# A change to a kernel

A Trainium2 kernel in Tile for eight cores. Each change is traced through the code before it is run; then its result is given, and at the end why.

## The inputs

From the reference program:

~~~python
kernel_name = 'mk_vit_tower_d1_tok_img768_r4_cad461'
~~~

The reference program's inputs, by name, type and shape, before any split over the cores:

~~~text
x: bfloat16 [64, 3, 96, 96]
L0_tok_ln1_g: bfloat16 [768]
L0_tok_ln1_b: bfloat16 [768]
L0_tok_W_lin: bfloat16 [768, 192]
L0_tok_b_lin: bfloat16 [192]
L0_tok_ln2_g: bfloat16 [192]
L0_tok_ln2_b: bfloat16 [192]
L0_tok_pos_embedding: bfloat16 [1, 37, 192]
L0_tok_cls_token: bfloat16 [1, 1, 192]
L0_attn_Wq: bfloat16 [192, 512]
L0_attn_Wk: bfloat16 [192, 512]
L0_attn_Wv: bfloat16 [192, 768]
L0_attn_Wrk: bfloat16 [32, 512]
L0_attn_r_w_bias: bfloat16 [8, 64]
L0_attn_r_r_bias: bfloat16 [8, 64]
L0_attn_Wo: bfloat16 [768, 192]
L0_attn_bo: bfloat16 [192]
L0_ffn_Wg: bfloat16 [192, 8]
L0_ffn_W1: bfloat16 [8, 192, 768]
L0_ffn_b1: bfloat16 [8, 768]
L0_ffn_W2: bfloat16 [8, 768, 192]
L0_ffn_b2: bfloat16 [8, 192]
~~~

## The kernel

This version passes the check below. Parts that the changes do not touch are left out, as marked.

~~~python
import numpy as np
import concourse.bass as bass
from concourse import mybir
f32 = mybir.dt.float32
bf16 = mybir.dt.bfloat16
u32 = mybir.dt.uint32
i32 = mybir.dt.int32
f16 = mybir.dt.float16
Act = mybir.ActivationFunctionType
Alu = mybir.AluOpType
AX = mybir.AxisListType
NB, T, D = 8, 37, 192
NT = NB * T
GRP = [(0, 3), (3, 3), (6, 2)]
CAP = int(1.25 * 64 * T * 2 / 8)
NREL = 2 * T - 1
ND = 2
NS = 8 - ND
def input_shard_spec():
    return {"x": (("core_a", "core_b", "hbm"), None, None, None)}
def _consts():
    import ml_dtypes
# ... lines 23 to 36 left out
    pos = np.arange(-T + 1, T, dtype=np.float32)
    pr = np.exp(np.log(T + 1) / 16).astype(np.float32)
# ... lines 39 to 48 left out
def kernel(tc, ins, outs):
# ... lines 50 to 55 left out
    RP = 8 * NREL
    rd = nc.dram_tensor("rel_scratch", [4, 128, RP], bf16)
    hd = nc.dram_tensor("h2_scratch", [NT, D], f32)
    nc.scalar.preload_act_table_set("natural_log_exp_and_others")
    from contextlib import ExitStack
    with ExitStack() as es:
        cp = es.enter_context(tc.sbuf_pool(name="cp", bufs=1))
        wk = es.enter_context(tc.sbuf_pool(name="wk", bufs=2))
        sm = es.enter_context(tc.sbuf_pool(name="sm", bufs=3))
# ... lines 65 to 70 left out
        def pmid(shape, dt, name):
            return pm_.tile(shape, dt, name=name)
        def persist(shape, dt, name):
            return cp.tile(shape, dt, name=name)
        def mmt(shape, name, dt=f32):
            return pp.tile(shape, dt, name=name, tag="mm", bufs=7)
        XN = [pa.tile([48, 1536], bf16, name=f"xn{c}") for c in range(3)]
        XW = [pa.tile([48, 6, 256], bf16, name=f"xw{c}") for c in range(3)]
        Wf = pa.tile([128, 2, 3, D], bf16, name="wlin")
# ... lines 80 to 82 left out
        ROWS = persist([42, D], bf16, "rows")
# ... lines 84 to 86 left out
        Wo = pmid([96, 8, D], bf16, "wo")
# ... lines 88 to 94 left out
        def xload(c, eng):
            base = x[0:1]
            eng.dma_start(out=XN[c][:], in_=bass.AP(base.tensor, base.offset + c * 9216, [[27648, NB], [1536, 6], [1, 1536]]))
# ... lines 98 to 119 left out
        ones = persist([128, 128], bf16, "ones")
        nc.vector.memset(ones[:], 1.0)
        wz = persist([128, 512], bf16, "wz")
# ... lines 123 to 125 left out
        XT = pa.tile([128, 6, NB, T], bf16, name="xtok")
        X2 = pa.tile([128, 6, NB, T], bf16, name="xsq")
        hnT = [pmid([96, 2, nb, 64], bf16, f"hnT{g}") for g, (b0, nb) in enumerate(GRP)]
        Q2 = [pmid([128, 4, nb, 64], bf16, f"q2{g}") for g, (b0, nb) in enumerate(GRP)]
        KZ = [pmid([128, 4, nb, 2, T], bf16, f"kz{g}") for g, (b0, nb) in enumerate(GRP)]
        rkZ = pmid([128, 4, 2, NREL], bf16, "rkz")
        RK = [pmid([128, 8, T], bf16, f"rk{j}") for j in range(4)]
        PP = [pmid([128, 8, 64], bf16, f"pp{j}") for j in range(4)]
        PL = persist([128, 3, 9], f32, "pl")
        xT = persist([97, 2, NT], bf16, "xT")
        GW = pa.tile([128, 6, D + 1], bf16, name="gw")
        nc.vector.memset(XT[:, :, :, 0:1], 0.0)
        nc.vector.memset(X2[:, :, :, 0:1], 0.0)
        pwarm = pp.tile([128, 512], f32, name="warm", tag="warm", bufs=1)
# ... lines 140 to 176 left out
        identf = persist([128, 128], f32, "identf")
# ... lines 178 to 182 left out
        WgF = persist([96, 2, 8], f32, "wgf")
# ... lines 184 to 192 left out
        tri = [persist([128, NT], bf16, f"tri{g}") for g in range(3)]
# ... lines 194 to 196 left out
        def rstd_of(var_ap, n, tag):
            l = sm.tile([128, 1], f32, name=f"ln_{tag}")
            nc.scalar.activation(l[:n], var_ap, Act.Ln, bias=epst[:n])
            yield
            r = sm.tile([128, 1], f32, name=f"rs_{tag}")
            ei = nc.scalar.activation(r[:n], l[:n], Act.Exp, scale=-0.5)
            if tag == "l4":
                e1s.append(ei)
            return r
        def heat(op, k=1):
            for _ in range(k):
                mm = nc.tensor.matmul(pwarm[:], lhsT=ones[:], rhs=wz[:], start=True, stop=True)
                tc.add_manual_dep(mm.ins, op.ins.name, mybir.DependencyInfo(mybir.DependencyClass.Sync, mybir.DependencyReason.DATA), reason="clock")
        def lnstats(src, n, tag):
            st = sm.tile([128, 6], f32, name=f"bs_{tag}")
            (heat if tag != 'l4' else (lambda o: None))(nc.vector.bn_stats(out=st[:n], in_=src))
            mv = sm.tile([128, 2], f32, name=f"mv_{tag}")
            yield
            nc.vector.bn_aggr(out=mv[:n], in_=st[:n])
            yield
            r = yield from rstd_of(mv[:n, 1:2], n, tag)
            return mv, r
# ... lines 219 to 221 left out
        V = [pmid([128, 768], bf16, f"v{j}") for j in range(4)]
        OT = [pmid([96, 8, nb * T], bf16, f"ot{g}") for g, (b0, nb) in enumerate(GRP)]
        RS = [pmid([128, 8, NREL], bf16, f"rs{j}") for j in range(4)]
# ... lines 225 to 227 left out
        PB = persist([111, D], f32, "pb")
        g2 = persist([111, D], f32, "g2")
        bo = persist([111, D], f32, "bo")
        def img(b):
            return (0, b) if b < 3 else (1, b - 3) if b < 6 else (2, b - 6)
        e1s, tanhs = [], []
        def after(a, b):
            tc.add_manual_dep(a.ins, b.ins.name, mybir.DependencyInfo(mybir.DependencyClass.NoSync, mybir.DependencyReason.DATA), reason="order")
        def drive(gens):
            gens = list(gens)
            while gens:
                nxt = []
                for gen in gens:
                    try:
                        next(gen)
                        nxt.append(gen)
                    except StopIteration:
                        pass
                gens = nxt
        def delayed(gen, k):
            for _ in range(k):
                yield
            yield from gen
        def tables():
            ps = mmt([128, 4, NREL], "ps_rk")
            for m in range(4):
                nc.tensor.matmul(ps[:, m], lhsT=Wrk[:, m * 128:(m + 1) * 128], rhs=peb, start=True, stop=True)
            for c in range(2):
                nc.scalar.copy(rkZ[c * 64:c * 64 + 64, :, c, :], ps[c * 64:c * 64 + 64])
        def rows_s():
            ps = mmt([111, D], "ps_s")
            for j in range(6):
                nc.tensor.matmul(ps[:], lhsT=ones[:, 0:111], rhs=GW[:, j, 0:D], start=(j == 0), stop=(j == 5))
            nc.scalar.copy(s_bc[:], ps[:])
        def rows_c():
            ps = mmt([111, D], "ps_c")
            nc.tensor.matmul(ps[:], lhsT=sel[3], rhs=ROWS[:], start=True, stop=False)
            for j in range(6):
                nc.tensor.matmul(ps[:], lhsT=Bl[:, j % 2, j // 2:j // 2 + 1].broadcast_to([128, 111]), rhs=Wf[:, j % 2, j // 2], start=False, stop=(j == 5))
            nc.scalar.copy(c_bc[:], ps[:])
        def rows_b():
            for i, dst in enumerate((PB, g2, bo)):
                ps = mmt([111, D], "ps_row")
                nc.tensor.matmul(ps[:], lhsT=sel[i], rhs=ROWS[:], start=True, stop=True)
                nc.scalar.copy(dst[:], ps[:])
        def tok(g):
# ... lines 274 to 283 left out
            s1 = sm.tile([128, 1], f32, name="s1")
            nc.vector.tensor_scalar(out=s1[:n], in0=ps[:n, D:D + 1], scalar1=-1.0 / 768, scalar2=None, op0=Alu.mult)
            yield
            mq = sm.tile([128, 1], f32, name="mq1")
            nc.vector.tensor_tensor(out=mq[:n], in0=s1[:n], in1=s1[:n], op=Alu.mult)
            yield
            vr = sm.tile([128, 1], f32, name="vr1")
# ... lines 291 to 294 left out
            nm = sm.tile([128, 1], f32, name="nm1")
            nc.vector.tensor_tensor(out=nm[:n], in0=s1[:n], in1=rs[:n], op=Alu.mult)
            yield
            t1 = wk.tile([111, D], f32, name="t1", bufs=3)
            heat(nc.vector.scalar_tensor_tensor(out=t1[:n], in0=s_bc[:n], scalar=nm[:n], in1=c_bc[:n], op0=Alu.mult, op1=Alu.add))
            yield
            y = wk.tile([111, D], f32, name="y", bufs=3)
# ... lines 302 to 304 left out
            yn = wk.tile([111, D], f32, name="yn")
# ... lines 306 to 311 left out
            hn = wk.tile([111, D], bf16, name="hn")
            nb_ = sm.tile([128, 1], f32, name="nb_")
# ... lines 314 to 321 left out
        def q_(g):
            b0, nb = GRP[g]
            n = nb * T
            ps = mmt([128, 4, n], "ps_q")
            for m in range(4):
                for k in range(2):
                    nc.tensor.matmul(ps[:, m], lhsT=Wq[:, k, m * 128:(m + 1) * 128], rhs=hnT[g][:, k, :, 0:T], start=(k == 0), stop=(k == 1))
            nc.vector.scalar_tensor_tensor(out=Q2[g][:, :, :, 0:T].rearrange("p m b t -> p (m b) t"), in0=ps[:].rearrange("p m (b t) -> p (m b) t", t=T), scalar=0.125, in1=rbf[:, 1, :].unsqueeze(2).broadcast_to([128, 4, n]), op0=Alu.mult, op1=Alu.add)
        def k_(g):
            b0, nb = GRP[g]
            n = nb * T
            ps = mmt([128, 4, n], "ps_k")
            for m in range(4):
                for k in range(2):
                    nc.tensor.matmul(ps[:, m], lhsT=Wk[:, k, m * 128:(m + 1) * 128], rhs=hnT[g][:, k, :, 0:T], start=(k == 0), stop=(k == 1))
            nc.scalar.copy(KZ[g][0:64, :, :, 0, :].rearrange("p m b t -> p (m b) t"), ps[0:64].rearrange("p m (b t) -> p (m b) t", t=T))
            nc.vector.tensor_copy(KZ[g][64:128, :, :, 1, :].rearrange("p m b t -> p (m b) t"), ps[64:128].rearrange("p m (b t) -> p (m b) t", t=T))
        def v_(j):
            hs2 = wk.tile([96, 2, 2, 64], bf16, name="hs2", bufs=4)
# ... lines 341 to 366 left out
        def rel_back(j):
            for i in range(2):
                base = rd[j]
                sk = bass.AP(base.tensor, base.offset + 64 * i * RP + T - 1, [[RP - 1, T], [NREL, 8], [1, T]])
                last = nc.sync.dma_start(out=RK[j][64 * i:64 * i + T], in_=sk)
            return last
        def attn(j):
            S = mmt([128, 8, T], "S")
            for i in range(2):
                r = slice(64 * i, 64 * i + 64)
                g, bi = img(2 * j + i)
                for m in range(4):
                    o = S[r, 2 * m:2 * m + 2, :]
                    nc.tensor.matmul(o, lhsT=Q2[g][:, m, bi, :], rhs=KZ[g][:, m, bi], start=(m == 0), stop=False, skip_group_check=True)
                    nc.tensor.matmul(o, lhsT=dB[:, m:m + 1].broadcast_to([128, 64]), rhs=KZ[g][:, m, bi], start=False, stop=False, skip_group_check=True)
                nc.tensor.matmul(S[r], lhsT=identb[:, r], rhs=RK[j][:], start=False, stop=True, skip_group_check=True)
            yield
            mx = sm.tile([128, 8], f32, name="mx")
            nc.vector.tensor_reduce(out=mx[:], in_=S[:], axis=AX.X, op=Alu.max)
            yield
            sd = wk.tile([128, 8, T], f32, name="sd")
            nc.vector.tensor_tensor(out=sd[:], in0=S[:], in1=mx[:].unsqueeze(2).broadcast_to([128, 8, T]), op=Alu.subtract)
            ex = wk.tile([128, 8, T], f32, name="ex")
            nc.scalar.activation(ex[:], sd[:], Act.Exp)
            yield
            su = sm.tile([128, 8], f32, name="su")
            nc.vector.tensor_reduce(out=su[:], in_=ex[:], axis=AX.X, op=Alu.add)
            ri = sm.tile([128, 8], f32, name="ri")
            nc.vector.reciprocal(ri[:], su[:])
            nc.gpsimd.tensor_tensor(out=PP[j][:, :, 0:T], in0=ex[:], in1=ri[:].unsqueeze(2).broadcast_to([128, 8, T]), op=Alu.mult)
            yield
            yield
            pt = mmt([128, 8, 64], "ptp", bf16)
            for i in range(2):
                r = slice(64 * i, 64 * i + 64)
                for hh in range(8):
                    nc.tensor.transpose(pt[r, hh, :], PP[j][r, hh, :], identb[r, r])
            PT = wk.tile([128, 8, T], bf16, name="PT")
            nc.scalar.copy(PT[:], pt[:, :, 0:T])
            yield
            for i in range(2):
                po = mmt([96, 8, T], f"po{i}")
                for hh in range(8):
                    nc.tensor.matmul(po[:, hh], lhsT=V[j][64 * i:64 * i + T, hh * 96:(hh + 1) * 96], rhs=PT[64 * i:64 * i + T, hh, :], start=True, stop=True)
                g, bi = img(2 * j + i)
                dst = OT[g][:, :, bi * T:(bi + 1) * T]
                if i == 0:
                    nc.vector.tensor_copy(dst, po[:])
                else:
                    nc.scalar.copy(dst, po[:])
        def wo(g):
            b0, nb = GRP[g]
            n = nb * T
            tsl = slice(b0 * T, b0 * T + n)
            ps = mmt([111, D], "ps_wo")
            for hh in range(8):
                nc.tensor.matmul(ps[:n], lhsT=OT[g][:, hh, :], rhs=Wo[:, hh], start=(hh == 0), stop=(hh == 7))
            yield
            nc.vector.tensor_tensor(out=h2[g][:n], in0=ps[:n], in1=hb[g][:n], op=Alu.add)
            nc.sync.dma_start(out=hd[tsl, :], in_=h2[g][:n])
            yield
            mv, rs = yield from lnstats(h2[g][:n], n, "l4")
            xf = wk.tile([111, D], f32, name="xf")
            nc.vector.tensor_scalar(out=xf[:n], in0=h2[g][:n], scalar1=mv[:n, 0:1], scalar2=rs[:n], op0=Alu.subtract, op1=Alu.mult)
            yield
            pt = mmt([96, 2, 128], "ps_xT")
            for k in range(2):
                nc.tensor.transpose(pt[:, k, 0:n], xf[:n, k * 96:(k + 1) * 96], identf[:n, :n])
            xTf = wk.tile([96, 2, 111], f32, name="xTf")
            nc.vector.tensor_copy(xTf[:, :, 0:n], pt[:, :, 0:n])
            nc.scalar.copy(xT[0:96, :, tsl], pt[:, :, 0:n])
            yield
            pg = mmt([111, 8], "ps_g")
            for k in range(2):
                nc.tensor.matmul(pg[:n], lhsT=xTf[:, k, 0:n], rhs=WgF[:, k], start=(k == 0), stop=(k == 1))
            yield
            m8 = sm.tile([128, 8], f32, name="m8")
            nc.vector.max(out=m8[:n], in_=pg[:n])
            yield
            i8 = sm.tile([128, 8], u32, name="i8")
            nc.vector.max_index(out=i8[:n], in_max=m8[:n], in_values=pg[:n])
            df = sm.tile([128, 1], f32, name="df")
            nc.vector.tensor_tensor(out=df[:n], in0=m8[:n, 1:2], in1=m8[:n, 0:1], op=Alu.subtract)
            th = sm.tile([128, 1], f32, name="th")
            tanhs.append(nc.scalar.activation(th[:n], df[:n], Act.Tanh, scale=0.5))
            yield
            i8f = sm.tile([128, 2], f32, name="i8f")
            nc.vector.tensor_copy(i8f[:n], i8[:n, 0:2])
            yield
            o1 = sm.tile([128, 8], f32, name="o1")
            nc.vector.tensor_scalar(out=o1[:n], in0=iota[:n, 0:8], scalar1=i8f[:n, 0:1], scalar2=None, op0=Alu.is_equal)
            o2 = sm.tile([128, 8], f32, name="o2")
            nc.vector.tensor_scalar(out=o2[:n], in0=iota[:n, 0:8], scalar1=i8f[:n, 1:2], scalar2=None, op0=Alu.is_equal)
            yield
            mk = sm.tile([128, 8], bf16, name="mk")
            nc.vector.tensor_tensor(out=mk[:n], in0=o1[:n], in1=o2[:n], op=Alu.add)
            Mk.append(mk)
            w0 = sm.tile([128, 1], f32, name="w0")
            nc.gpsimd.tensor_scalar(out=w0[:n], in0=th[:n], scalar1=-0.5, scalar2=0.5, op0=Alu.mult, op1=Alu.add)
            nc.gpsimd.tensor_scalar(out=PL[:n, g, 8:9], in0=w0[:n], scalar1=0.75, scalar2=None, op0=Alu.subtract)
            nc.gpsimd.tensor_tensor(out=PL[:n, g, 0:8], in0=o1[:n], in1=o2[:n], op=Alu.add)
            nc.gpsimd.tensor_copy(xb[g][:n], xf[:n])
            post.append((n, th, w0, o1, o2))
        xb = [persist([111, D], bf16, f"xb{g}") for g in range(3)]
        Mk, PM = [], []
        post = []
        rows_c()
        rows_b()
# ... lines 475 to 477 left out
        drive([delayed(toks[0], 0), delayed(toks[1], 2), delayed(toks[2], 4)])
        pa_cm.__exit__(None, None, None)
        tables()
        q_(0)
# ... lines 482 to 491 left out
        for e in range(4):
            dw = nc.sync.dma_start(out=W2[e][:].rearrange("p e k r n -> p (e k) (r n)"), in_=ins["L0_ffn_W2"][2 * e:2 * e + 2].rearrange("e (k p r) n -> p (e k) (r n)", p=128, r=2))
            after(dw, last)
        after(nc.sync.dma_start(out=b2[:], in_=ins["L0_ffn_b2"][:, :]), dw)
        for j in range(4):
            v_(j)
        drive([delayed(attn(j), j) for j in range(4)])
        iota1 = persist([128, 128], f16, "iota1")
        nc.gpsimd.tensor_scalar(out=iota1[:], in0=iota[:, 0:128], scalar1=1.0, scalar2=None, op0=Alu.add)
        xgT = persist([97, 2, NS * 128], bf16, "xgT")
        nc.gpsimd.memset(xgT[96:97], 1.0)
        S_ = [persist([111, NS, 128], bf16, f"S{g}") for g in range(3)]
        drive([delayed(wo(g), g) for g in range(3)])
        pp_cm.__exit__(None, None, None)
        pm_cm.__exit__(None, None, None)
        pb = es.enter_context(tc.sbuf_pool(name="pb", bufs=1, reuse_waits="tile"))
        G = persist([128, 8, 27], f32, "G")
        grp8 = [list(range(8))]
        with tc.collective(replica_groups=grp8, shared_outs=[G[:]], sems=1) as cc:
            (recv,) = cc.sems
            cc.remote_dma_broadcast_einops(G[:], PL[:].rearrange("p a b -> p (a b)"), remote_sem=recv, repeat="R p f -> S p R f")
            cc.wait_inc(recv, 16, acquire=[G[:]])
        pre = nc.scalar.preload_act_table_set("gelu_and_others")
        for i_ in e1s:
            after(pre, i_)
        for i_ in tanhs:
            after(i_, pre)
        pq = es.enter_context(tc.psum_pool(name="pq", bufs=1, reuse_waits="tile"))
        def pa_t(shape, name, dt=f32):
            return pq.tile(shape, dt, name=name, tag="a", bufs=4)
        def ph_t(name):
            return pq.tile([128, 2, 512], f32, name=name, tag="ph", bufs=2)
        Hd = [pb.tile([128, 6, NT], bf16, name=f"hd{e}") for e in range(ND)]
        Hs = [pb.tile([128, 6, 128], bf16, name=f"hs{e}") for e in range(NS)]
        OB = [persist([74, 2, D], bf16, f"ob{h}") for h in range(2)]
        OUTR = [pb.tile([74, 8, 2 * D], bf16, name=f"outr{h}") for h in range(2)]
        Y = [pb.tile([128, D], bf16, name=f"y{e}") for e in range(NS)]
        TT = pb.tile([128, NS, NT], bf16, name="tt")
        C = [pb.tile([128, NT], bf16, name=f"C{q}") for q in range(27)]
        Yd = [pb.tile([74, 4, D], f32, name=f"yd{e}") for e in range(ND)]
        h2P = pb.tile([74, 2, 2, D], f32, name="h2p")
        accP = pb.tile([74, 4, D], f32, name="accp")
        cs6 = [slice((m // 2) * 256 + m % 2, (m // 2) * 256 + 256, 2) for m in range(6)]
        BLK = [slice(148 * (b // 2) + b % 2, 148 * (b // 2) + 148, 2) for b in range(4)]
        nc.sync.dma_start(out=h2P[:].rearrange("p h x d -> p h (x d)"), in_=hd[:, :].rearrange("(h p x) d -> p h (x d)", h=2, x=2))
        PM = []
        for g, (b0, nb) in enumerate(GRP):
            n = nb * T
            tsl = slice(b0 * T, b0 * T + n)
            pos = pa_t([111, 8], "pos")
            for gg in range(g + 1):
                n2 = GRP[gg][1] * T
                nc.tensor.matmul(pos[:n], lhsT=tri[gg][:n2, tsl], rhs=Mk[gg][:n2], start=(gg == 0), stop=(gg == g))
            pm = sm.tile([128, 8], f32, name="pm")
            nc.vector.scalar_tensor_tensor(out=pm[:n], in0=pos[:n], scalar=1.0, in1=Mk[g][:n], op0=Alu.add, op1=Alu.mult)
            PM.append(pm)
            nc.vector.tensor_tensor(out=S_[g][:n], in0=iota1[:n].unsqueeze(1).broadcast_to([n, NS, 128]), in1=pm[:n, ND:8].unsqueeze(2).broadcast_to([n, NS, 128]), op=Alu.is_equal)
        pw = pa_t([128, NT], "pw")
        for g, (b0, nb) in enumerate(GRP):
            n = nb * T
            nc.tensor.transpose(pw[:, b0 * T:b0 * T + n], PL[:n, g, 8:9].broadcast_to([n, 128]), identf[:n, :n])
        OW = persist([128, NT], f32, "OW")
        nc.vector.tensor_copy(OW[:], pw[:])
        pc = pa_t([1, 8], "pc")
        for g in range(3):
            n = GRP[g][1] * T
            nc.tensor.matmul(pc[:], lhsT=ones[:n, 0:1], rhs=Mk[g][:n], start=(g == 0), stop=(g == 2))
        fl = persist([1, 8], i32, "fl")
        nc.vector.tensor_scalar(out=fl[:], in0=pc[:], scalar1=128.0, scalar2=None, op0=Alu.is_gt)
        NF = NS // 2
        fp = persist([1, NF], i32, "fp")
        nc.gpsimd.tensor_tensor(out=fp[:], in0=fl[:, ND:8:2], in1=fl[:, ND + 1:8:2], op=Alu.add)
        def up_d(e, c0, c1):
            for q in range(3):
                ph = ph_t("phd")
                for r in range(2):
                    nc.tensor.matmul(ph[:, r, c0:c1], lhsT=W1[:, e, 0, cs6[2 * q + r]], rhs=xT[:, 0, c0:c1], start=True, stop=False)
                    nc.tensor.matmul(ph[:, r, c0:c1], lhsT=W1[0:96, e, 1, cs6[2 * q + r]], rhs=xT[0:96, 1, c0:c1], start=False, stop=True)
                after(nc.scalar.activation(Hd[e][:, 2 * q:2 * q + 2, c0:c1], ph[:, :, c0:c1], Act.Gelu), pre)
        def w2(e, m):
            return W2[e // 2][:, e % 2, m // 2, m % 2]
        for e in range(ND):
            up_d(e, 0, 222)
        for e in range(ND):
            up_d(e, 222, NT)
        for e in range(ND):
            for b in range(4):
                py = pa_t([74, D], "pyd")
                for m in range(6):
                    nc.tensor.matmul(py[:], lhsT=Hd[e][:, m, BLK[b]], rhs=w2(e, m), start=(m == 0), stop=(m == 5))
                if b % 2:
                    nc.vector.tensor_copy(Yd[e][:, b], py[:])
                else:
                    nc.scalar.copy(Yd[e][:, b], py[:])
        W_ = NS * 128
        gx = [(k, c0, min(512, W_ - c0), pa_t([96, min(512, W_ - c0)], f"gx{k}")) for c0 in range(0, W_, 512) for k in range(2)]
        for g, (b0, nb) in enumerate(GRP):
            n = nb * T
            for k, c0, w, t in gx:
                nc.tensor.matmul(t[:], lhsT=xb[g][:n, k * 96:(k + 1) * 96], rhs=S_[g][:n, c0 // 128:(c0 + w) // 128].rearrange("p e s -> p (e s)"), start=(g == 0), stop=(g == 2))
        for k, c0, w, t in gx:
            if k == 0:
                nc.vector.tensor_copy(xgT[0:96, k, c0:c0 + w], t[:])
            else:
                nc.scalar.copy(xgT[0:96, k, c0:c0 + w], t[:])
        pgt = pa_t([8, NT], "pgt")
        for g, (b0, nb) in enumerate(GRP):
            n, th, w0, o1, o2 = post[g]
            w1 = sm.tile([128, 1], f32, name="w1")
            nc.gpsimd.tensor_scalar(out=w1[:n], in0=th[:n], scalar1=0.5, scalar2=0.5, op0=Alu.mult, op1=Alu.add)
            g1 = sm.tile([128, 8], f32, name="g1")
            nc.gpsimd.tensor_scalar(out=g1[:n], in0=o1[:n], scalar1=w0[:n], scalar2=None, op0=Alu.mult)
            g2_ = sm.tile([128, 8], f32, name="g2_")
            nc.gpsimd.tensor_scalar(out=g2_[:n], in0=o2[:n], scalar1=w1[:n], scalar2=None, op0=Alu.mult)
            gt = sm.tile([128, 8], f32, name="gt")
            nc.gpsimd.tensor_tensor(out=gt[:n], in0=g1[:n], in1=g2_[:n], op=Alu.add)
            nc.tensor.transpose(pgt[:, b0 * T:b0 * T + n], gt[:n], identf[:n, :n])
        gtT = persist([8, NT], f32, "gtT")
        nc.vector.tensor_copy(gtT[:], pgt[:])
        NA = 6
        NP = 6
        Mb = persist([128, 27, 8], bf16, "Mb")
        nc.gpsimd.tensor_copy(Mb[:, 24:27], PL[:, :, 0:8])
        Gv = G[:].rearrange("p r (a b) -> p r a b", b=9)
        Ga = persist([128, 8, 3], f32, "Ga")
        nc.vector.tensor_tensor(out=Ga[:], in0=Gv[:, :, :, 8], in1=delta[:].unsqueeze(2).broadcast_to([128, 8, 3]), op=Alu.add)
        nc.gpsimd.tensor_scalar(out=Mb[:, 0:NA].rearrange("p (r a) e -> p r a e", a=3), in0=Gv[:, 0:NA // 3, :, 0:8], scalar1=0.5, scalar2=None, op0=Alu.mult)
        nc.gpsimd.tensor_copy(Mb[:, NA:24].rearrange("p (r a) e -> p r a e", a=3), Gv[:, NA // 3:8, :, 0:8])
        hsum = persist([128, 8], f32, "hsum")
        nc.vector.tensor_reduce(out=hsum[:], in_=Mb[:, 0:NA].rearrange("p q e -> p e q"), axis=AX.X, op=Alu.add)
        hsb = persist([128, 8], bf16, "hsb")
        nc.gpsimd.tensor_copy(hsb[:], hsum[:])
        def cmp(eng, q):
            return eng.tensor_scalar(out=C[q][:], in0=OW[:], scalar1=Ga[:, q // 3, q % 3:q % 3 + 1], scalar2=None, op0=Alu.is_lt)
        for q in range(NA):
            after(nc.scalar.activation(C[q][:], OW[:], Act.Sign, scale=-1.0, bias=Ga[:, q // 3, q % 3:q % 3 + 1]), pre)
        for q in range(NA, NA + NP):
            cmp(nc.gpsimd, q)
        for q in range(NA + NP, 24):
            cmp(nc.vector, q)
        for g in range(3):
            c1 = wk.tile([128, NT], f32, name="c1")
            nc.vector.scalar_tensor_tensor(out=c1[:], in0=OW[:], scalar=PL[:, g, 8:9], in1=tri[g][:], op0=Alu.is_equal, op1=Alu.mult)
            nc.vector.scalar_tensor_tensor(out=C[24 + g][:], in0=OW[:], scalar=PL[:, g, 8:9], in1=c1[:], op0=Alu.is_lt, op1=Alu.add)
        for i in range(NS):
            e = ND + i
            ph = ph_t("ph")
            pv = ph[:].rearrange("p a b -> p (a b)").rearrange("p (m s) -> p m s", s=128)
            ss = slice(i * 128, i * 128 + 128)
            for m in range(6):
                lu = nc.tensor.matmul(pv[:, m], lhsT=W1[:, e, 0, cs6[m]], rhs=xgT[:, 0, ss], start=True, stop=False)
                lu = nc.tensor.matmul(pv[:, m], lhsT=W1[0:96, e, 1, cs6[m]], rhs=xgT[0:96, 1, ss], start=False, stop=True)
            after(nc.scalar.activation(Hs[i][:], pv[:, 0:6], Act.Gelu), pre)
        for c in range(NS // 3):
            pt = pa_t([128, 3, 298], "ptt", bf16)
            for i in range(3):
                for g, (b0, nb) in enumerate(GRP):
                    n = nb * T
                    nc.tensor.transpose(pt[:, i, g * 112:g * 112 + n], S_[g][:n, c * 3 + i, :], identb[:n, :n])
            cp_ = nc.vector.tensor_copy if c % 2 else nc.scalar.copy
            cp_(TT[:, c * 3:c * 3 + 3, 0:222].rearrange("p i (g t) -> p i g t", t=111), pt[:, :, 0:224].rearrange("p i (g t) -> p i g t", t=112)[:, :, :, 0:111])
            cp_(TT[:, c * 3:c * 3 + 3, 222:296], pt[:, :, 224:298])
        pr = pa_t([8, NT], "pr")
        for i, q in enumerate([24, 25, 26] + list(range(24))):
            mm = nc.tensor.matmul(pr[:], lhsT=Mb[:, q], rhs=C[q][:], start=(i == 0), stop=False)
            if i == 0:
                after(mm, lu)
        lr = nc.tensor.matmul(pr[:], lhsT=hsb[:], rhs=ones[:, 0:1].broadcast_to([128, NT]), start=False, stop=True)
        wkT = persist([8, NT], f32, "wkT")
        nc.vector.scalar_tensor_tensor(out=wkT[:], in0=pr[:], scalar=float(CAP), in1=gtT[:], op0=Alu.is_lt, op1=Alu.mult)
        wkTb = persist([8, NT], bf16, "wkTb")
        nc.gpsimd.tensor_copy(wkTb[:], wkT[:])
        pk = pa_t([111, 3, 8], "pkn")
        for g, (b0, nb) in enumerate(GRP):
            n = nb * T
            nc.tensor.transpose(pk[:n, g], wkT[:, b0 * T:b0 * T + n], identf[:8, :8])
        wkN = persist([111, 3, 8], bf16, "wkN")
        for g, n in ((0, 111), (2, 74)):
            nc.vector.tensor_copy(wkN[:n, g:max(g, 1) + 1], pk[:n, g:max(g, 1) + 1])
        pk = pa_t([74, 4, 8], "pkp")
        for b in range(4):
            nc.tensor.transpose(pk[:, b], wkT[:, BLK[b]], identf[:8, :8])
        wkP = persist([74, 4, 8], f32, "wkP")
        nc.vector.tensor_copy(wkP[:], pk[:])
        pws = pa_t([128, NS], "pws")
        for i in range(NS):
            for g in range(3):
                n = GRP[g][1] * T
                nc.tensor.matmul(pws[:, i:i + 1], lhsT=S_[g][:n, i, :], rhs=wkN[:n, g, ND + i:ND + i + 1], start=(g == 0), stop=(g == 2))
        ws = persist([128, NS], f32, "ws")
        nc.vector.tensor_copy(ws[:], pws[:])
        for i in range(NS):
            py = pa_t([128, D], "py")
            for m in range(6):
                mm = nc.tensor.matmul(py[:], lhsT=Hs[i][:, m, :], rhs=w2(ND + i, m), start=(m == 0), stop=(m == 5))
                after(mm, lr)
            if i % 2:
                nc.vector.tensor_scalar(out=Y[i][:], in0=py[:], scalar1=ws[:, i:i + 1], scalar2=None, op0=Alu.mult)
            else:
                nc.scalar.activation(Y[i][:], py[:], Act.Copy, scale=ws[:, i:i + 1])
        for b in range(4):
            nc.vector.scalar_tensor_tensor(out=accP[:, b], in0=Yd[0][:, b], scalar=wkP[:, b, 0:1], in1=h2P[:, b // 2, b % 2], op0=Alu.mult, op1=Alu.add)
            for e in range(1, ND):
                nc.vector.scalar_tensor_tensor(out=accP[:, b], in0=Yd[e][:, b], scalar=wkP[:, b, e:e + 1], in1=accP[:, b], op0=Alu.mult, op1=Alu.add)
        ENG = [mybir.EngineType.PE, mybir.EngineType.Activation, mybir.EngineType.Pool]
        Hf = pb.tile([128, 6, NT], bf16, name="hf")
        for f in range(NF):
            fv = nc.values_load(fp[0:1, f:f + 1], engines=ENG, min_val=0, max_val=2)
            with tc.If(fv > 0):
                pt8 = pa_t([8, NT], "pt8")
                for g, (b0, nb) in enumerate(GRP):
                    n = nb * T
                    ov = sm.tile([128, 8], f32, name="ov")
                    nc.gpsimd.tensor_scalar(out=ov[:n], in0=PM[g][:n], scalar1=128.0, scalar2=None, op0=Alu.is_gt)
                    nc.gpsimd.tensor_tensor(out=ov[:n], in0=ov[:n], in1=wkN[:n, g], op=Alu.mult)
                    nc.tensor.transpose(pt8[:, b0 * T:b0 * T + n], ov[:n], identf[:n, :n])
                oT = sm.tile([8, NT], f32, name="oT", bufs=1)
                nc.scalar.copy(oT[:], pt8[:])
                pq4 = pa_t([74, 4, 8], "pq4")
                for b in range(4):
                    nc.tensor.transpose(pq4[:, b], oT[:, BLK[b]], identf[:8, :8])
                oP = sm.tile([74, 4, 8], f32, name="oP", bufs=1)
                nc.scalar.copy(oP[:], pq4[:])
                for e in (ND + 2 * f, ND + 2 * f + 1):
                    ev = nc.values_load(fl[0:1, e:e + 1], engines=ENG, min_val=0, max_val=1)
                    with tc.If(ev > 0):
                        for m in range(6):
                            pf = pa_t([128, NT], "pf")
                            nc.tensor.matmul(pf[:], lhsT=W1[:, e, 0, cs6[m]], rhs=xT[:, 0, :], start=True, stop=False)
                            nc.tensor.matmul(pf[:], lhsT=W1[0:96, e, 1, cs6[m]], rhs=xT[0:96, 1, :], start=False, stop=True)
                            nc.scalar.activation(Hf[:, m, :], pf[:], Act.Gelu)
                        for b in range(4):
                            py = pa_t([74, D], "pyf")
                            for m in range(6):
                                nc.tensor.matmul(py[:], lhsT=Hf[:, m, BLK[b]], rhs=w2(e, m), start=(m == 0), stop=(m == 5))
                            yf = wk.tile([74, D], f32, name="yf")
                            nc.scalar.activation(yf[:], py[:], Act.Copy, scale=oP[:, b, e:e + 1])
                            nc.gpsimd.tensor_tensor(out=accP[:, b], in0=accP[:, b], in1=yf[:], op=Alu.add)
        po = [ph_t(f"po{h}") for h in range(2)]
        for b in range(4):
            nc.tensor.matmul(po[b // 2][:74, b % 2, 0:D], lhsT=wkTb[:, BLK[b]], rhs=b2[:], start=True, stop=False)
        for i in range(NS):
            for b in range(4):
                nc.tensor.matmul(po[b // 2][:74, b % 2, 0:D], lhsT=TT[:, i, BLK[b]], rhs=Y[i][:], start=False, stop=(i == NS - 1))
        of = out[:].rearrange("(r b) t d -> r (b t) d", r=8)
        for h in range(2):
            nc.vector.tensor_tensor(out=OB[h][:], in0=po[h][:74, :, 0:D], in1=accP[:, 2 * h:2 * h + 2], op=Alu.add)
            with tc.collective(replica_groups=grp8, shared_outs=[OUTR[h][:]], sems=1) as cc:
                (recv,) = cc.sems
                cc.remote_dma_broadcast_einops(OUTR[h][:], OB[h][:].rearrange("p x d -> p (x d)"), remote_sem=recv, repeat="R p f -> S p R f")
                cc.wait_inc(recv, 16, acquire=[OUTR[h][:]])
            nc.sync.dma_start(out=of[:, 148 * h:148 * h + 148].rearrange("r (p x) d -> p r (x d)", x=2), in_=OUTR[h][:])
~~~

## The check

Each version is built for the chip and then run in the instruction-level simulator with its race detector on. The run must end, and the outputs must be finite and agree with the reference within bounds. A version can fail by a data race, a semaphore race, a deadlock, NaN or inf, wrong values, a read of memory that it has not written, or a refusal by the build. The simulator fills memory that was never written with NaN and refuses most reads of bytes that still belong to an earlier tile. Tile gives a tile its slot at its first write; tiles of one tag take their slots in the order in which the code first writes them, while other ready work may be reordered; a deadlock over slots is found when the kernel is built.

## Change 1, to the kernel above

~~~diff
--- before.py
+++ after.py
@@ -414,13 +414,20 @@
                     nc.vector.tensor_copy(dst, po[:])
                 else:
                     nc.scalar.copy(dst, po[:])
+        CO = (2, 1, 1)
+        def cool(op, k):
+            for _ in range(k):
+                mm = nc.tensor.matmul(pwarm[:], lhsT=ones[:], rhs=wz[:], start=True, stop=True)
+                after(mm, op)
         def wo(g):
             b0, nb = GRP[g]
             n = nb * T
             tsl = slice(b0 * T, b0 * T + n)
             ps = mmt([111, D], "ps_wo")
             for hh in range(8):
-                nc.tensor.matmul(ps[:n], lhsT=OT[g][:, hh, :], rhs=Wo[:, hh], start=(hh == 0), stop=(hh == 7))
+                lt = nc.tensor.matmul(ps[:n], lhsT=OT[g][:, hh, :], rhs=Wo[:, hh], start=(hh == 0), stop=(hh == 7))
+            if g == 2:
+                cool(lt, CO[0])
             yield
             nc.vector.tensor_tensor(out=h2[g][:n], in0=ps[:n], in1=hb[g][:n], op=Alu.add)
             nc.sync.dma_start(out=hd[tsl, :], in_=h2[g][:n])
@@ -431,14 +438,16 @@
             yield
             pt = mmt([96, 2, 128], "ps_xT")
             for k in range(2):
-                nc.tensor.transpose(pt[:, k, 0:n], xf[:n, k * 96:(k + 1) * 96], identf[:n, :n])
+                lt = nc.tensor.transpose(pt[:, k, 0:n], xf[:n, k * 96:(k + 1) * 96], identf[:n, :n])
+            cool(lt, CO[1])
             xTf = wk.tile([96, 2, 111], f32, name="xTf")
             nc.vector.tensor_copy(xTf[:, :, 0:n], pt[:, :, 0:n])
-            nc.scalar.copy(xT[0:96, :, tsl], pt[:, :, 0:n])
+            (nc.scalar.copy if g == 0 else nc.gpsimd.tensor_copy)(xT[0:96, :, tsl], pt[:, :, 0:n] if g == 0 else xTf[:, :, 0:n])
             yield
             pg = mmt([111, 8], "ps_g")
             for k in range(2):
-                nc.tensor.matmul(pg[:n], lhsT=xTf[:, k, 0:n], rhs=WgF[:, k], start=(k == 0), stop=(k == 1))
+                lt = nc.tensor.matmul(pg[:n], lhsT=xTf[:, k, 0:n], rhs=WgF[:, k], start=(k == 0), stop=(k == 1))
+            cool(lt, CO[2])
             yield
             m8 = sm.tile([128, 8], f32, name="m8")
             nc.vector.max(out=m8[:n], in_=pg[:n])
@@ -459,7 +468,8 @@
             nc.vector.tensor_scalar(out=o2[:n], in0=iota[:n, 0:8], scalar1=i8f[:n, 1:2], scalar2=None, op0=Alu.is_equal)
             yield
             mk = sm.tile([128, 8], bf16, name="mk")
-            nc.vector.tensor_tensor(out=mk[:n], in0=o1[:n], in1=o2[:n], op=Alu.add)
+            mkl = nc.vector.tensor_tensor(out=mk[:n], in0=o1[:n], in1=o2[:n], op=Alu.add)
+            mkis.append(mkl)
             Mk.append(mk)
             w0 = sm.tile([128, 1], f32, name="w0")
             nc.gpsimd.tensor_scalar(out=w0[:n], in0=th[:n], scalar1=-0.5, scalar2=0.5, op0=Alu.mult, op1=Alu.add)
@@ -468,7 +478,7 @@
             nc.gpsimd.tensor_copy(xb[g][:n], xf[:n])
             post.append((n, th, w0, o1, o2))
         xb = [persist([111, D], bf16, f"xb{g}") for g in range(3)]
-        Mk, PM = [], []
+        Mk, PM, mkis = [], [], []
         post = []
         rows_c()
         rows_b()
@@ -518,7 +528,9 @@
             after(i_, pre)
         pq = es.enter_context(tc.psum_pool(name="pq", bufs=1, reuse_waits="tile"))
         def pa_t(shape, name, dt=f32):
-            return pq.tile(shape, dt, name=name, tag="a", bufs=4)
+            return pq.tile(shape, dt, name=name, tag="a", bufs=3)
+        def pb_t(shape, name):
+            return pq.tile(shape, f32, name=name, tag="b", bufs=1)
         def ph_t(name):
             return pq.tile([128, 2, 512], f32, name=name, tag="ph", bufs=2)
         Hd = [pb.tile([128, 6, NT], bf16, name=f"hd{e}") for e in range(ND)]
@@ -534,30 +546,33 @@
         cs6 = [slice((m // 2) * 256 + m % 2, (m // 2) * 256 + 256, 2) for m in range(6)]
         BLK = [slice(148 * (b // 2) + b % 2, 148 * (b // 2) + 148, 2) for b in range(4)]
         nc.sync.dma_start(out=h2P[:].rearrange("p h x d -> p h (x d)"), in_=hd[:, :].rearrange("(h p x) d -> p h (x d)", h=2, x=2))
+        gt3 = persist([111, 3, 8], f32, "gt3")
+        nc.gpsimd.memset(gt3[:], 0.0)
         PM = []
+        pos = pb_t([111, 4, 8], "pos")
         for g, (b0, nb) in enumerate(GRP):
             n = nb * T
             tsl = slice(b0 * T, b0 * T + n)
-            pos = pa_t([111, 8], "pos")
             for gg in range(g + 1):
                 n2 = GRP[gg][1] * T
-                nc.tensor.matmul(pos[:n], lhsT=tri[gg][:n2, tsl], rhs=Mk[gg][:n2], start=(gg == 0), stop=(gg == g))
+                nc.tensor.matmul(pos[:n, g], lhsT=tri[gg][:n2, tsl], rhs=Mk[gg][:n2], start=(gg == 0), stop=(gg == g))
             pm = sm.tile([128, 8], f32, name="pm")
-            nc.vector.scalar_tensor_tensor(out=pm[:n], in0=pos[:n], scalar=1.0, in1=Mk[g][:n], op0=Alu.add, op1=Alu.mult)
+            after(nc.vector.scalar_tensor_tensor(out=pm[:n], in0=pos[:n, g], scalar=1.0, in1=Mk[g][:n], op0=Alu.add, op1=Alu.mult), mkis[2])
             PM.append(pm)
-            nc.vector.tensor_tensor(out=S_[g][:n], in0=iota1[:n].unsqueeze(1).broadcast_to([n, NS, 128]), in1=pm[:n, ND:8].unsqueeze(2).broadcast_to([n, NS, 128]), op=Alu.is_equal)
-        pw = pa_t([128, NT], "pw")
+        for g in range(3):
+            n = GRP[g][1] * T
+            nc.tensor.matmul(pos[0:1, 3], lhsT=ones[:n, 0:1], rhs=Mk[g][:n], start=(g == 0), stop=(g == 2))
+        fl = persist([1, 8], i32, "fl")
+        nc.vector.tensor_scalar(out=fl[:], in0=pos[0:1, 3], scalar1=128.0, scalar2=None, op0=Alu.is_gt)
+        for g in range(3):
+            n = GRP[g][1] * T
+            sl = nc.vector.tensor_tensor(out=S_[g][:n], in0=iota1[:n].unsqueeze(1).broadcast_to([n, NS, 128]), in1=PM[g][:n, ND:8].unsqueeze(2).broadcast_to([n, NS, 128]), op=Alu.is_equal)
+        pw = pb_t([128, NT], "pw")
         for g, (b0, nb) in enumerate(GRP):
             n = nb * T
             nc.tensor.transpose(pw[:, b0 * T:b0 * T + n], PL[:n, g, 8:9].broadcast_to([n, 128]), identf[:n, :n])
         OW = persist([128, NT], f32, "OW")
         nc.vector.tensor_copy(OW[:], pw[:])
-        pc = pa_t([1, 8], "pc")
-        for g in range(3):
-            n = GRP[g][1] * T
-            nc.tensor.matmul(pc[:], lhsT=ones[:n, 0:1], rhs=Mk[g][:n], start=(g == 0), stop=(g == 2))
-        fl = persist([1, 8], i32, "fl")
-        nc.vector.tensor_scalar(out=fl[:], in0=pc[:], scalar1=128.0, scalar2=None, op0=Alu.is_gt)
         NF = NS // 2
         fp = persist([1, NF], i32, "fp")
         nc.gpsimd.tensor_tensor(out=fp[:], in0=fl[:, ND:8:2], in1=fl[:, ND + 1:8:2], op=Alu.add)
@@ -583,18 +598,16 @@
                     nc.vector.tensor_copy(Yd[e][:, b], py[:])
                 else:
                     nc.scalar.copy(Yd[e][:, b], py[:])
-        W_ = NS * 128
-        gx = [(k, c0, min(512, W_ - c0), pa_t([96, min(512, W_ - c0)], f"gx{k}")) for c0 in range(0, W_, 512) for k in range(2)]
+        gx = [pa_t([96, 512], f"gx{k}") for k in range(2)]
+        gy = pa_t([96, 2, 256], "gy")
         for g, (b0, nb) in enumerate(GRP):
             n = nb * T
-            for k, c0, w, t in gx:
-                nc.tensor.matmul(t[:], lhsT=xb[g][:n, k * 96:(k + 1) * 96], rhs=S_[g][:n, c0 // 128:(c0 + w) // 128].rearrange("p e s -> p (e s)"), start=(g == 0), stop=(g == 2))
-        for k, c0, w, t in gx:
-            if k == 0:
-                nc.vector.tensor_copy(xgT[0:96, k, c0:c0 + w], t[:])
-            else:
-                nc.scalar.copy(xgT[0:96, k, c0:c0 + w], t[:])
-        pgt = pa_t([8, NT], "pgt")
+            for k in range(2):
+                xl = xb[g][:n, k * 96:(k + 1) * 96]
+                nc.tensor.matmul(gx[k][:], lhsT=xl, rhs=S_[g][:n, 0:4].rearrange("p e s -> p (e s)"), start=(g == 0), stop=(g == 2))
+                nc.tensor.matmul(gy[:, k], lhsT=xl, rhs=S_[g][:n, 4:6].rearrange("p e s -> p (e s)"), start=(g == 0 and k == 0), stop=(g == 2), skip_group_check=True)
+        xc = [nc.vector.tensor_copy(xgT[0:96, 0, 0:512], gx[0][:]), nc.scalar.copy(xgT[0:96, 1, 0:512], gx[1][:])]
+        xc.append(nc.vector.tensor_copy(xgT[0:96, :, 512:768], gy[:]))
         for g, (b0, nb) in enumerate(GRP):
             n, th, w0, o1, o2 = post[g]
             w1 = sm.tile([128, 1], f32, name="w1")
@@ -603,11 +616,7 @@
             nc.gpsimd.tensor_scalar(out=g1[:n], in0=o1[:n], scalar1=w0[:n], scalar2=None, op0=Alu.mult)
             g2_ = sm.tile([128, 8], f32, name="g2_")
             nc.gpsimd.tensor_scalar(out=g2_[:n], in0=o2[:n], scalar1=w1[:n], scalar2=None, op0=Alu.mult)
-            gt = sm.tile([128, 8], f32, name="gt")
-            nc.gpsimd.tensor_tensor(out=gt[:n], in0=g1[:n], in1=g2_[:n], op=Alu.add)
-            nc.tensor.transpose(pgt[:, b0 * T:b0 * T + n], gt[:n], identf[:n, :n])
-        gtT = persist([8, NT], f32, "gtT")
-        nc.vector.tensor_copy(gtT[:], pgt[:])
+            nc.gpsimd.tensor_tensor(out=gt3[:n, g], in0=g1[:n], in1=g2_[:n], op=Alu.add)
         NA = 6
         NP = 6
         Mb = persist([128, 27, 8], bf16, "Mb")
@@ -623,16 +632,21 @@
         nc.gpsimd.tensor_copy(hsb[:], hsum[:])
         def cmp(eng, q):
             return eng.tensor_scalar(out=C[q][:], in0=OW[:], scalar1=Ga[:, q // 3, q % 3:q % 3 + 1], scalar2=None, op0=Alu.is_lt)
+        acs, dcs = [], []
         for q in range(NA):
-            after(nc.scalar.activation(C[q][:], OW[:], Act.Sign, scale=-1.0, bias=Ga[:, q // 3, q % 3:q % 3 + 1]), pre)
+            acs.append(nc.scalar.activation(C[q][:], OW[:], Act.Sign, scale=-1.0, bias=Ga[:, q // 3, q % 3:q % 3 + 1]))
+            after(acs[-1], pre)
         for q in range(NA, NA + NP):
             cmp(nc.gpsimd, q)
         for q in range(NA + NP, 24):
-            cmp(nc.vector, q)
+            dcs.append(cmp(nc.vector, q))
         for g in range(3):
             c1 = wk.tile([128, NT], f32, name="c1")
             nc.vector.scalar_tensor_tensor(out=c1[:], in0=OW[:], scalar=PL[:, g, 8:9], in1=tri[g][:], op0=Alu.is_equal, op1=Alu.mult)
             nc.vector.scalar_tensor_tensor(out=C[24 + g][:], in0=OW[:], scalar=PL[:, g, 8:9], in1=c1[:], op0=Alu.is_lt, op1=Alu.add)
+        after(xc[1], acs[-1])
+        after(xc[0], dcs[5])
+        after(dcs[0], sl)
         for i in range(NS):
             e = ND + i
             ph = ph_t("ph")
@@ -651,48 +665,39 @@
             cp_ = nc.vector.tensor_copy if c % 2 else nc.scalar.copy
             cp_(TT[:, c * 3:c * 3 + 3, 0:222].rearrange("p i (g t) -> p i g t", t=111), pt[:, :, 0:224].rearrange("p i (g t) -> p i g t", t=112)[:, :, :, 0:111])
             cp_(TT[:, c * 3:c * 3 + 3, 222:296], pt[:, :, 224:298])
-        pr = pa_t([8, NT], "pr")
-        for i, q in enumerate([24, 25, 26] + list(range(24))):
-            mm = nc.tensor.matmul(pr[:], lhsT=Mb[:, q], rhs=C[q][:], start=(i == 0), stop=False)
-            if i == 0:
-                after(mm, lu)
-        lr = nc.tensor.matmul(pr[:], lhsT=hsb[:], rhs=ones[:, 0:1].broadcast_to([128, NT]), start=False, stop=True)
-        wkT = persist([8, NT], f32, "wkT")
-        nc.vector.scalar_tensor_tensor(out=wkT[:], in0=pr[:], scalar=float(CAP), in1=gtT[:], op0=Alu.is_lt, op1=Alu.mult)
-        wkTb = persist([8, NT], bf16, "wkTb")
-        nc.gpsimd.tensor_copy(wkTb[:], wkT[:])
-        pk = pa_t([111, 3, 8], "pkn")
-        for g, (b0, nb) in enumerate(GRP):
-            n = nb * T
-            nc.tensor.transpose(pk[:n, g], wkT[:, b0 * T:b0 * T + n], identf[:8, :8])
+        pr = pb_t([128, 3, 8], "pr")
+        pi = 0
+        for i, q in enumerate([24, 25, 26] + list(range(24)) + [27]):
+            for g, (b0, nb) in enumerate(GRP):
+                w = 128 if g < 2 else nb * T
+                mm = nc.tensor.matmul(pr[:w, g], lhsT=ones[:, 0:w] if q == 27 else C[q][:, b0 * T:b0 * T + w], rhs=hsb[:] if q == 27 else Mb[:, q], start=(i == 0 and g == 0), stop=(i == 27), skip_group_check=True)
+                if i == 0:
+                    after(mm, lu)
+        lr = mm
+        wkF = persist([111, 3, 8], f32, "wkF")
+        nc.vector.scalar_tensor_tensor(out=wkF[:], in0=pr[:111], scalar=float(CAP), in1=gt3[:], op0=Alu.is_lt, op1=Alu.mult)
         wkN = persist([111, 3, 8], bf16, "wkN")
-        for g, n in ((0, 111), (2, 74)):
-            nc.vector.tensor_copy(wkN[:n, g:max(g, 1) + 1], pk[:n, g:max(g, 1) + 1])
-        pk = pa_t([74, 4, 8], "pkp")
-        for b in range(4):
-            nc.tensor.transpose(pk[:, b], wkT[:, BLK[b]], identf[:8, :8])
-        wkP = persist([74, 4, 8], f32, "wkP")
-        nc.vector.tensor_copy(wkP[:], pk[:])
-        pws = pa_t([128, NS], "pws")
+        nc.vector.tensor_copy(wkN[:], wkF[:])
+        pws = pb_t([128, NS], "pws")
         for i in range(NS):
             for g in range(3):
                 n = GRP[g][1] * T
                 nc.tensor.matmul(pws[:, i:i + 1], lhsT=S_[g][:n, i, :], rhs=wkN[:n, g, ND + i:ND + i + 1], start=(g == 0), stop=(g == 2))
         ws = persist([128, NS], f32, "ws")
         nc.vector.tensor_copy(ws[:], pws[:])
-        for i in range(NS):
-            py = pa_t([128, D], "py")
-            for m in range(6):
-                mm = nc.tensor.matmul(py[:], lhsT=Hs[i][:, m, :], rhs=w2(ND + i, m), start=(m == 0), stop=(m == 5))
-                after(mm, lr)
-            if i % 2:
-                nc.vector.tensor_scalar(out=Y[i][:], in0=py[:], scalar1=ws[:, i:i + 1], scalar2=None, op0=Alu.mult)
-            else:
-                nc.scalar.activation(Y[i][:], py[:], Act.Copy, scale=ws[:, i:i + 1])
+        pk = pb_t([8, NT], "pkt")
+        for g, (b0, nb) in enumerate(GRP):
+            n = nb * T
+            nc.tensor.transpose(pk[:, b0 * T:b0 * T + n], wkF[:n, g], identf[:n, :n])
+        wkT = persist([8, NT], f32, "wkT")
+        nc.scalar.copy(wkT[:], pk[:])
+        wkTb = persist([8, NT], bf16, "wkTb")
+        nc.gpsimd.tensor_copy(wkTb[:], wkT[:])
+        pk = pb_t([74, 4, 8], "pkp")
         for b in range(4):
-            nc.vector.scalar_tensor_tensor(out=accP[:, b], in0=Yd[0][:, b], scalar=wkP[:, b, 0:1], in1=h2P[:, b // 2, b % 2], op0=Alu.mult, op1=Alu.add)
-            for e in range(1, ND):
-                nc.vector.scalar_tensor_tensor(out=accP[:, b], in0=Yd[e][:, b], scalar=wkP[:, b, e:e + 1], in1=accP[:, b], op0=Alu.mult, op1=Alu.add)
+            nc.tensor.transpose(pk[:, b], wkT[:, BLK[b]], identf[:8, :8])
+        wkP = persist([74, 4, 8], f32, "wkP")
+        nc.vector.tensor_copy(wkP[:], pk[:])
         ENG = [mybir.EngineType.PE, mybir.EngineType.Activation, mybir.EngineType.Pool]
         Hf = pb.tile([128, 6, NT], bf16, name="hf")
         for f in range(NF):
@@ -703,7 +708,7 @@
                     n = nb * T
                     ov = sm.tile([128, 8], f32, name="ov")
                     nc.gpsimd.tensor_scalar(out=ov[:n], in0=PM[g][:n], scalar1=128.0, scalar2=None, op0=Alu.is_gt)
-                    nc.gpsimd.tensor_tensor(out=ov[:n], in0=ov[:n], in1=wkN[:n, g], op=Alu.mult)
+                    nc.gpsimd.tensor_tensor(out=ov[:n], in0=ov[:n], in1=wkF[:n, g], op=Alu.mult)
                     nc.tensor.transpose(pt8[:, b0 * T:b0 * T + n], ov[:n], identf[:n, :n])
                 oT = sm.tile([8, NT], f32, name="oT", bufs=1)
                 nc.scalar.copy(oT[:], pt8[:])
@@ -726,7 +731,20 @@
                                 nc.tensor.matmul(py[:], lhsT=Hf[:, m, BLK[b]], rhs=w2(e, m), start=(m == 0), stop=(m == 5))
                             yf = wk.tile([74, D], f32, name="yf")
                             nc.scalar.activation(yf[:], py[:], Act.Copy, scale=oP[:, b, e:e + 1])
-                            nc.gpsimd.tensor_tensor(out=accP[:, b], in0=accP[:, b], in1=yf[:], op=Alu.add)
+                            nc.gpsimd.tensor_tensor(out=h2P[:, b // 2, b % 2], in0=h2P[:, b // 2, b % 2], in1=yf[:], op=Alu.add)
+        for i in range(NS):
+            py = pa_t([128, D], "py")
+            for m in range(6):
+                mm = nc.tensor.matmul(py[:], lhsT=Hs[i][:, m, :], rhs=w2(ND + i, m), start=(m == 0), stop=(m == 5))
+                after(mm, lr)
+            if i % 2:
+                nc.vector.tensor_scalar(out=Y[i][:], in0=py[:], scalar1=ws[:, i:i + 1], scalar2=None, op0=Alu.mult)
+            else:
+                nc.scalar.activation(Y[i][:], py[:], Act.Copy, scale=ws[:, i:i + 1])
+        for b in range(4):
+            nc.vector.scalar_tensor_tensor(out=accP[:, b], in0=Yd[0][:, b], scalar=wkP[:, b, 0:1], in1=h2P[:, b // 2, b % 2], op0=Alu.mult, op1=Alu.add)
+            for e in range(1, ND):
+                nc.vector.scalar_tensor_tensor(out=accP[:, b], in0=Yd[e][:, b], scalar=wkP[:, b, e:e + 1], in1=accP[:, b], op0=Alu.mult, op1=Alu.add)
         po = [ph_t(f"po{h}") for h in range(2)]
         for b in range(4):
             nc.tensor.matmul(po[b // 2][:74, b % 2, 0:D], lhsT=wkTb[:, BLK[b]], rhs=b2[:], start=True, stop=False)
@@ -736,8 +754,10 @@
         of = out[:].rearrange("(r b) t d -> r (b t) d", r=8)
         for h in range(2):
             nc.vector.tensor_tensor(out=OB[h][:], in0=po[h][:74, :, 0:D], in1=accP[:, 2 * h:2 * h + 2], op=Alu.add)
-            with tc.collective(replica_groups=grp8, shared_outs=[OUTR[h][:]], sems=1) as cc:
-                (recv,) = cc.sems
-                cc.remote_dma_broadcast_einops(OUTR[h][:], OB[h][:].rearrange("p x d -> p (x d)"), remote_sem=recv, repeat="R p f -> S p R f")
-                cc.wait_inc(recv, 16, acquire=[OUTR[h][:]])
+        with tc.collective(replica_groups=grp8, shared_outs=[OUTR[0][:], OUTR[1][:]], sems=2) as cc:
+            for h in range(2):
+                cc.remote_dma_broadcast_einops(OUTR[h][:], OB[h][:].rearrange("p x d -> p (x d)"), remote_sem=cc.sems[h], repeat="R p f -> S p R f")
+            for h in range(2):
+                cc.wait_inc(cc.sems[h], 16, acquire=[OUTR[h][:]])
+        for h in range(2):
             nc.sync.dma_start(out=of[:, 148 * h:148 * h + 148].rearrange("r (p x) d -> p r (x d)", x=2), in_=OUTR[h][:])
~~~

### Trace

1. Hunks in order.
 - wo: `cool` matmuls into `pwarm` (tag "warm"); xT copied by GpSimd from `xTf` for g > 0.
 - `mkis` collects the mk adds.
 - Pool `pq`: tag "a" goes from 4 to 3 bufs; new tag "b" has 1 buf.
 - New `gt3` [111,3,8], memset to 0. `pos` becomes one tile [111,4,8] whose column 3 replaces `pc`; `fl` and S_ move; `pw` moves to "b".
 - gx becomes two tiles plus `gy` [96,2,256]; `pgt` and `gtT` are removed; gt is written into `gt3`.
 - `after` edges on xc, acs, dcs and sl.
 - `pr` becomes [128,3,8] with tokens on partitions; `wkF` and `wkN` come from it; `pws`, `pkt` and `pkp` go on "b".
 - The overflow branch uses `wkF` and adds into `h2P`; Y and accP move after it.
 - One collective with two semaphores replaces two collectives.

2. PSUM space. Tag "a" takes 3 banks, "b" 1, and "ph" 2 × [2,512] f32 = 2 × 2 banks = 4. The total is 8 of 8. Widths: `gx` is 512 f32 = 2048 bytes, `gy` is 2·256·4 = 2048, `pw` is 296·4 = 1184, `ptt` is 3·298·2 = 1788. Each fits one bank.

3. `cool`: `mm = nc.tensor.matmul(pwarm[:], lhsT=ones[:], rhs=wz[:], ...)` then `after(mm, op)`. `pwarm` is written only by TensorE in the printed lines, and `pp` is still open in wo. ones is memset in print; the fill of `wz` falls in a gap, but `heat` reads the same bytes. `lt` is bound before every call. No wait is left dangling.

4. GpSimd copy of xT. For g = 1, 2 the source is `xTf[:, :, 0:n]`, in SBUF, written by `nc.vector.tensor_copy(xTf[:, :, 0:n], pt...)` one line earlier. The Trainium skill's PSUM page bars GpSimd from PSUM; this operand is not there. The output is bf16 SBUF at 0:96, which is legal.

5. `pos` in one bank. Does a later start=True spoil an earlier group? g=0: one matmul. g=1: gg=0 starts, gg=1 adds. g=2: three matmuls. Column 3: three matmuls. In code order each group ends before the next start, and a start clears bits, not data, so finished sums stay. A reordered issue would hurt: g=2's first matmul needs only Mk[0] and could be ready before g=1's second. All write the same tile and bank, and Tile's bank-level dependencies keep such TensorE writes in queue order. That leaves a small doubt about scheduling, no shown fault. The reads are `pos[:n, g]` and `pos[0:1, 3]`, exactly the written partitions (111, 111, 74, 1).

6. Slots of "b". The order of first writes is pos, pw, pr, pws, pkt, pkp. pos is freed by the three pm ops and `fl`; pw by the OW copy; pr by wkF; pws by ws; pkt by wkT; pkp by wkP. pm carries `after(..., mkis[2])`, an edge back to a wo instruction. None of these readers needs a later "b" tile, so there is no cycle.

7. Slots of "a". Eight `pyd`, then gx0, gy, gx1 fill all three; `ptt` waits on one. `after(xc[0], dcs[5])` and `after(xc[1], acs[-1])` point forward. dcs[5] is cmp q = 17, which needs OW and Ga, and acs[-1] is q = 5, which needs OW, Ga and pre. OW needs pw on "b", Ga needs G. `after(dcs[0], sl)` needs S_, made from PM. None of them needs `ptt`, `ph` or xgT. The chain is acyclic.

8. `gy`. g=0,k=0 starts and clears the bank on quadrants 0 to 2 (96 partitions). g=0,k=1 finds clear bits and overwrites columns 256–511. g=1 and g=2 add. Both halves are written on all 96 partitions before `xc.append(... gy[:])`.

9. `gt3` is memset whole, then `gt3[:n, g]` is written for n = 111, 111, 74. So gt3[74:111, 2] is 0. wkF reads it over the full 111 × 3 × 8 with every byte defined.

10. `pr`, the writers. `w = 128 if g < 2 else nb * T`. Trip i=0 (q=24): g=0 takes C[:, 0:128] into pr[0:128, 0], start=True, clearing all four quadrants. g=1 takes C[:, 111:239] into pr[0:128, 1]. g=2 takes C[:, 222:296], 74 columns, into pr[0:74, 2]. Middle trip i=14 (q=11) repeats the shapes without start. Last trip i=27 (q=27) uses ones[:, 0:w] and hsb: 128, 128, 74 again. Accumulation is sound: one start, later groups overwriting where bits are clear, then adding.

11. `pr`, the reader: `nc.vector.scalar_tensor_tensor(out=wkF[:], in0=pr[:111], ...)`. It reads partitions 0 to 110 of all three columns. Are partitions 74 to 110 of pr[:, 2] ever written? No trip in step 10 names them; w for g=2 is 74 on every i. No memset of pr is printed. So 37 partitions × 8 f32 (32 bytes, offsets 64 to 95 of the bank) have no writer under this tile.

12. Whose bytes are they? Tag "b" has one slot. The previous tenant is `pw` [128,296], whose transposes write all 128 partitions in columns 0 to 295, so offsets 64–95 on partitions 74–110 hold pw data. Setting has_written bits on a quadrant's inactive partitions leaves data untouched, so the matmul does not define them. Does gt3 = 0 close it? It would make the product 0, since is_lt yields 0 or 1, so values would come out right. It does not remove the read, and the check refuses most reads of bytes that still belong to an earlier tile. The removed code copied `pk[:n, ...]` with n = 111 for groups 0–1 and 74 for group 2; the new line has no such split. This fault stands on every schedule and every core.

13. The rest. wkN copies all of wkF, defined if step 11 went through. `pkt` transposes wkF[:n, g] to 8 × n and fills 111+111+74 = 296 columns. The overflow adds go to h2P, loaded earlier by DMA, and accP is computed after them. Y is written before its matmuls. The collective waits `cc.sems[h]` for 16 per buffer, one semaphore each, before the output DMAs. Nothing fails here.

14. Weighing. Lines left out do not bear on pr. The scheduling doubt of step 5 is possible at most; the read of pr[74:111, 2] is certain, and comes before any output. The forecast is a refused read of bytes that still hold pw's data, at the wkF instruction.

Verdict before the run: it reads memory that it has not written, or goes out of bounds (chance of passing: 8 in 100).

### Result

The version read memory that it had not written, or went out of bounds.

~~~text
concourse.bass_interp.WorkerFailure: Worker process crashed during simulation: 1 (exit code 1), 2 (exit code 1), 3 (exit code 1), 4 (exit code 1), 5 (exit code 1), 6 (exit code 1), 7 (exit code 1), 8 (exit code 1)
Worker 1 raised RuntimeError: Attempt to read data for psum tensor pr_1619 (id: 97) accessed memory that's potentially conflicting with
- pw_1285 (line 533, id: 65)
(The other workers' errors are in this exception's `raised`, and on stderr.)
~~~

## Trying a fix

Steps 10 to 12 found it: `pr_1619` is the one-slot "b" tile, `pw_1285` its previous tenant, and `in0=pr[:111]` is the read. A repair can restore the 111/74 split; `wkN` then needs it too, because its whole copy would read `wkF[74:111, 2]` unwritten.

~~~diff
--- before.py
+++ after.py
@@ -676,7 +676,9 @@
         lr = mm
         wkF = persist([111, 3, 8], f32, "wkF")
-        nc.vector.scalar_tensor_tensor(out=wkF[:], in0=pr[:111], scalar=float(CAP), in1=gt3[:], op0=Alu.is_lt, op1=Alu.mult)
         wkN = persist([111, 3, 8], bf16, "wkN")
-        nc.vector.tensor_copy(wkN[:], wkF[:])
+        for g, n in ((0, 111), (2, 74)):
+            gs = slice(g, max(g, 1) + 1)
+            nc.vector.scalar_tensor_tensor(out=wkF[:n, gs], in0=pr[:n, gs], scalar=float(CAP), in1=gt3[:n, gs], op0=Alu.is_lt, op1=Alu.mult)
+            nc.vector.tensor_copy(wkN[:n, gs], wkF[:n, gs])
         pws = pb_t([128, NS], "pws")
         for i in range(NS):
~~~

Every read of `pr` now names partitions that its matmuls wrote: 111 for groups 0 and 1, 74 for group 2. `pws`, `pkt` and the overflow branch read `wkF` or `wkN` only at `[:n, g]`, so the undefined corner stays unread. No space or slot is added, only two more Vector instructions. The remaining risk is a fault that the crash hid, in the moved overflow branch or the merged collective; none shows in the code. Chance of passing: 87 in 100.

The patched version passed the check.

The pass bears out the cause: with the 111/74 split the refused read is gone. The patch cures the fault, though the patched version was not run on a chip. It gives up the two single wide Vector instructions and keeps the rest of the change. By the code, a Vector memset of `pr` before its matmuls would also define the rows. No run tested the `wkN` split alone.

## Why change 1 failed

The check refuses most reads of bytes that still belong to an earlier tile, this one among them; that rule decides the case. Before the change `pr` [8, NT] was written whole, and the copies from `pk` into `wkN` took only the rows that the transposes had filled.

By the code only the checker objects. `is_lt` gives 0 or 1, `gt3` is zero in those rows, and every later use of group 2 except the whole `wkN` copy takes 74 rows, so a chip would get the same used values (not run).

The trace in hindsight. The forecast was right, and the deciding steps 10 to 12 hold. Step 13 is loose where it says that the collective waits: `cc.wait_inc` only declares the count, and it is the output DMAs, which read the buffers named in `acquire`, that wait for it; the order it drew from this holds. Step 3 leaned on the left-out fill of `wz`. Step 5 credits Tile's bank-level dependencies with keeping the matmuls into `pos` in order, and rightly: between two TensorE writes to one bank of one tile Tile keeps queue order and adds no wait. It left a scheduling doubt there; the patched version keeps those lines and passes, which settles it for the simulator only. The slot orders of steps 6 and 7 are kept there too, and that version built.

To carry over. When a change turns a result so that tokens lie on partitions, in groups of unequal length, compare the partitions each group's matmul writes with those one wide read covers, above all where the tile reuses a one-buffer PSUM tag.
